# A change to a kernel

A Trainium2 kernel in raw Bass. Each change is traced through the code before it is run; then its result is given, and at the end why.

## The inputs

From the reference program:

~~~python
kernel_name = 'mk_prb_d1_jaxref_r8_260678'
_drawn_inputs = setup_inputs
def setup_inputs(seed: int=0):
    np.random.seed(seed)
    _w = jnp.asarray
    def _L0_attn_setup():
        import jax, jax.numpy as jnp
        import numpy as np
        DIM = 128
        HEADS = 16
        DIM_HEAD = 64
        SOFTCLAMP = 50.0
        def _rmsnorm(x, w):
            eps = jnp.finfo(x.dtype).eps
            var = jnp.mean(jnp.square(x), axis=-1, keepdims=True)
            return x * jax.lax.rsqrt(var + eps) * w
        def _head_rmsnorm(x, gamma):
            norm = jnp.linalg.norm(x, axis=-1, keepdims=True)
            normed = x / jnp.maximum(norm, 1e-12)
            scale = (gamma + 1.0) * DIM_HEAD ** 0.5
            return normed * scale[None, :, None, :]
        key = jax.random.key(seed)
        ks = jax.random.split(key, 7)
        b, n = (4, 256)
        di = HEADS * DIM_HEAD
        s = 0.02
        return {'tokens': jax.random.normal(ks[0], (b, n, DIM), dtype=jnp.float32), 'norm_w': jnp.ones((DIM,), dtype=jnp.float32), 'Wq': jax.random.normal(ks[1], (DIM, di), dtype=jnp.float32) * s, 'Wkv': jax.random.normal(ks[2], (DIM, 2 * di), dtype=jnp.float32) * s, 'Wo': jax.random.normal(ks[3], (di, DIM), dtype=jnp.float32) * s, 'q_gamma': jnp.zeros((HEADS, DIM_HEAD), dtype=jnp.float32), 'k_gamma': jnp.zeros((HEADS, DIM_HEAD), dtype=jnp.float32)}
    _L0_attn_in = _L0_attn_setup()
    def _L0_ffn_setup():
        import jax, jax.numpy as jnp
        import numpy as np
        LORA_DIM = 16
        LORA_TOKEN_INDEX = 1
        B, S, D, H = (4, 256, 128, 512)
        key = jax.random.key(seed)
        ks = jax.random.split(key, 6)
        x = jax.random.normal(ks[0], (B, S, D), dtype=jnp.float32)
        W1 = jax.random.normal(ks[1], (H, D), dtype=jnp.float32) * 0.02
        b1 = jnp.zeros((H,), dtype=jnp.float32)
        W2 = jax.random.normal(ks[2], (D, H), dtype=jnp.float32) * 0.02
        b2 = jnp.zeros((D,), dtype=jnp.float32)
        scale = jnp.asarray(0.001, dtype=jnp.float32)
        return {'x': x, 'W1': W1, 'b1': b1, 'W2': W2, 'b2': b2, 'scale': scale}
    _L0_ffn_in = _L0_ffn_setup()
    _d = {'L0_attn_tokens': _L0_attn_in['tokens'], 'L0_attn_norm_w': _L0_attn_in['norm_w'], 'L0_attn_Wq': _L0_attn_in['Wq'], 'L0_attn_Wkv': _L0_attn_in['Wkv'], 'L0_attn_Wo': _L0_attn_in['Wo'], 'L0_attn_q_gamma': _L0_attn_in['q_gamma'], 'L0_attn_k_gamma': _L0_attn_in['k_gamma'], 'L0_ffn_W1': _L0_ffn_in['W1'], 'L0_ffn_b1': _L0_ffn_in['b1'], 'L0_ffn_W2': _L0_ffn_in['W2'], 'L0_ffn_b2': _L0_ffn_in['b2'], 'L0_ffn_scale': _L0_ffn_in['scale']}
    _x0 = _d['L0_attn_tokens']
    _d['L0_attn_tokens'] = jax.random.normal(jax.random.fold_in(jax.random.key(seed), 1), (32, 256, 128), dtype=_x0.dtype)
    del _x0
    return _d
def setup_inputs(seed=0):
    import zlib
    import numpy as np
    out = dict(_drawn_inputs(seed))
    spreads = {'L0_attn_norm_w': (1.0, 0.6),
     'L0_attn_q_gamma': (0.0, 0.8),
     'L0_attn_k_gamma': (0.0, 0.8),
     'L0_ffn_b1': (0.0, 0.322),
     'L0_ffn_b2': (0.0, 0.1)}
    factors = {'L0_attn_Wq': 3.341, 'L0_attn_Wkv': 2.957, 'L0_attn_Wo': 2.948}
    for name, (base, spread) in spreads.items():
        noise = np.random.default_rng([zlib.crc32(name.encode()), seed]).standard_normal(out[name].shape)
        drawn = base * np.exp(spread * noise) if base else spread * noise
        out[name] = jnp.asarray(drawn.astype(out[name].dtype))
    for name, factor in factors.items():
        out[name] = (out[name] * factor).astype(out[name].dtype)
    return out
~~~

## The kernel

This version passes the check below. Parts that the changes do not touch are left out, as marked.

~~~python
from contextlib import ExitStack
import concourse.bass as bass
from concourse import mybir
F32 = mybir.dt.float32
F32R = mybir.dt.float32r
BF16 = mybir.dt.bfloat16
F16 = mybir.dt.float16
I32 = mybir.dt.int32
ALU = mybir.AluOpType
ACT = mybir.ActivationFunctionType
AX_X = mybir.AxisListType.X
P = 128
HEADS = 16
DH = 64
PAIRS = HEADS // 2
HIDDEN = 512
HC = HIDDEN // P
RANK = 4
BLOCK = 32
ROWS = 2 * BLOCK + 2 * RANK
SOFTCLAMP = 50.0
LN_EPS = 1e-5
RMS_EPS = 2.0 ** -23
NORM2_MIN = 1e-24
RSQRT_SEED = float(0x5F3759DF)
LIFT = 4.1588830833596715
AUX_BANKS = 3
AUX = [
    (1, "k", 0, 1), (1, "k", 1, 1), (1, "q", 2, 1),
    (2, "qkT", 4, 0), (2, "qkT", 5, 0),
    (3, "q", 3, 1), (3, "k", 2, 1),
    (4, "k", 3, 1), (4, "oT", 0, -1),
    (5, "oT", 1, -1), (5, "low", 0, 0),
    (6, "oT", 2, -1), (6, "v", 0, 1),
    (7, "oT", 3, -1), (7, "qkT", 6, 0),
    (8, "qkT", 7, 0), (8, "v", 1, 1),
    (9, "hid", 0, 0), (9, "hid", 1, 0),
    (10, "low", 1, 0),
    (11, "v", 2, 1), (11, "v", 3, 1), (11, "xhT", 0, 2),
    (12, "qkT", 0, 1), (12, "qkT", 1, 1),
    (13, "xnT", 0, 2),
    (14, "q", 0, 2), (14, "q", 1, 2),
    (15, "qkT", 2, 1), (15, "qkT", 3, 1),
]
assert len(AUX) % AUX_BANKS == 0
PER_BATCH = {"xhT": 1, "xnT": 1, "q": 4, "k": 4, "v": 4, "oT": 4, "low": 2, "qkT": 8, "hid": 2}
STAGE = {2: "turn", 1: "front", 0: "attn", -1: "back"}
SCORE_BANKS = 2
RING = 4
VALUES_LAG = 3
VECTOR_STEPS = [
    [("result",), ("sum", 0), ("select_rows",)],
    [("sum", 1), ("divide",), ("splits",)],
    [("splits",), ("select_low",)],
    [("divide",), ("splits",), ("sum", 2), ("norm_stats",)],
    [("sum", 3), ("sum", 4), ("normalise", 3, 0)],
    [("divide",), ("updates",), ("sum", 5)],
    [("sum", 6), ("splits",), ("sum", 7)],
    [("seed",), ("divide",), ("splits",)],
    [("splits",)],
    [("divide",), ("norm_apply",)],
    [("normalise", 0, 1), ("updates",)],
    [("splits",), ("divide",)],
    [("normalise", 1, 1), ("splits",)],
    [("divide",), ("normalise", 2, 1)],
    [("splits",)],
    [("splits",), ("divide",)],
]
POOL_STEPS = [
    [("lo",)],
    [("lo",)],
    [("lo",), ("square", 0)],
    [("lo",), ("square", 1)],
    [("lo",), ("square", 2)],
    [("lo",), ("square", 3)],
    [("lo",), ("rstd",)],
    [("lo",), ("newton", 0)],
    [("lo",), ("newton", 1)],
    [("lo",), ("newton", 2)],
    [("lo",), ("bias",)],
    [("lo",)],
    [("lo",)],
    [("lo",)],
    [("lo",)],
    [("lo",)],
]
SELECT_SLOT = 3
STORE_SLOT = 12
Y_PRODUCTS = {5: 4, 7: 2, 9: 3, 10: 6, 12: 2, 13: 5, 15: 2}
class Step:
    def __init__(self, half, odd, stages):
        self.half, self.odd, self.stages = half, odd, stages
        self.number = None if not isinstance(half, int) else 2 * half + odd
    def batch(self, ahead):
        m = self.odd + ahead
        return 2 * self.half + m, m % 2, self.half + m // 2
def stages_of(n, batches):
    out = set()
    if 0 <= n < batches:
        out.add("attn")
    if 0 <= n + 1 < batches:
        out.add("front")
    if 0 <= n + 2 < batches:
        out.add("turn")
        if n > -2:
            out.add("norm")
    if 0 <= n + 3 < batches:
        out.add("load")
    if 0 <= n - 1 < batches:
        out.add("back")
    if 0 <= n - 2 < batches:
        out.add("store")
    return out
def block_kernel(nc, tokens, norm_w, wq, wkv, wo, q_gamma, k_gamma, w1, b1, w2, b2, scale, out):
    batches, seq, dim = tokens.shape
    TT = seq // P
    assert dim == P and TT == 2 and wq.shape[1] == HEADS * DH and w1.shape[0] == HIDDEN and batches % 2 == 0
    QK = 2 * HEADS * DH
    QKV = QK + HEADS * DH
    with ExitStack() as ctx:
        def sb(name, shape, dt=F32):
            return ctx.enter_context(nc.sbuf_tensor(name, shape, dt))
        def sem(name):
            return ctx.enter_context(nc.semaphore(name))
        ps_scores = ctx.enter_context(nc.psum_tensor("ps_scores", [P, SCORE_BANKS, 512], F32))
        ps_o = ctx.enter_context(nc.psum_tensor("ps_o", [P, 2, 512], F32))
        ps_aux = ctx.enter_context(nc.psum_tensor("ps_aux", [P, AUX_BANKS, 512], F32))
        ps_y = ctx.enter_context(nc.psum_tensor("ps_y", [P, 512], F32))
        ident = sb("ident", [P, P])
# ... lines 130 to 151 left out
        rstd = sb("rstd", [P, 2, TT])
        xn = sb("xn", [P, 2, TT, P])
        xh = sb("xh", [P, TT, P])
        xnT = sb("xnT", [P, 2, seq])
        xhT_hi = sb("xhT_hi", [P, 2, seq], F32R)
        xhT_lo = sb("xhT_lo", [P, 2, seq], F32R)
        qk = sb("qk", [P, 2, TT, QK])
# ... lines 159 to 163 left out
        sq_k = sb("sq_k", [P, 2, 512])
# ... lines 165 to 167 left out
        rnorm = sb("rnorm", [P, TT * 2 * HEADS])
        newton_a = sb("newton_a", [P, TT * 2 * HEADS])
        newton_b = sb("newton_b", [P, TT * 2 * HEADS])
        heads_T = sb("heads_T", [P, PAIRS, 2, 2, seq], F16)
        v_hi = sb("v_hi", [P, 2, TT, HEADS, DH + 1], BF16)
        v_lo = sb("v_lo", [P, 2, TT, HEADS, DH], BF16)
        clamped = sb("clamped", [P, RING, TT * seq])
# ... lines 175 to 178 left out
        oT = sb("oT", [P, PAIRS, seq])
# ... lines 180 to 185 left out
        hid = sb("hid", [P, 2, HC, seq])
# ... lines 187 to 212 left out
        k_squared = sem("k_squared")
        norm2_made = sem("norm2_made")
        seed_made = sem("seed_made")
        newton_step = sem("newton_step")
        q_scaled = sem("q_scaled")
        qk_normed = sem("qk_normed")
        scores_done = sem("scores_done")
# ... lines 220 to 223 left out
        rden_made = sem("rden_made")
        o_normed = sem("o_normed")
        aux_filled = {k: sem(f"{k}_filled") for k in PER_BATCH}
        xT_hi_made = sem("xT_hi_made")
        xT_split = sem("xT_split")
        xnT_copied = sem("xnT_copied")
        k_copied = sem("k_copied")
        v_hi_made = sem("v_hi_made")
        v_split = sem("v_split")
        qkT_hi_made = sem("qkT_hi_made")
        qkT_split = sem("qkT_split")
        oT_copied = sem("oT_copied")
        sel_copied = sem("sel_copied")
        low_made = sem("low_made")
        weff_made = sem("weff_made")
        gelu_done = sem("gelu_done")
        y_filled = sem("y_filled")
        xb2_made = sem("xb2_made")
        y_added = sem("y_added")
        AUX_READ = {"xhT": (xT_split, 1), "xnT": (xnT_copied, 1), "q": (q_scaled, 1), "k": (k_copied, 1),
                    "v": (v_split, 1), "qkT": (qkT_split, 1),
                    "oT": (oT_copied, 1), "low": (weff_made, 1), "hid": (gelu_done, 2)}
        def wait(eng, s, value):
            if isinstance(value, int) and value <= 0:
                return
            eng.wait_ge(s, value)
# ... lines 250 to 260 left out
        def aux_tasks(st, slot, kinds):
            for i, (s, kind, k, ahead) in enumerate(AUX):
                if s == slot and kind in kinds and STAGE[ahead] in st.stages:
                    yield i, kind, k, ahead
        def head_of(st, slot, lag):
            ahead, head = (0, slot - lag) if slot >= lag else (-1, slot - lag + HEADS)
            there = "attn" if ahead == 0 else "back"
            return (ahead, head) if there in st.stages else None
        def run_all(eng, run):
            for n in range(-2, batches + 2):
                st = Step(n // 2, n % 2, stages_of(n, batches))
                st.before = stages_of(n - 1, batches)
                run(st)
        block = ctx.enter_context(nc.Block())
        @block.sync
        def _(sp):
            def x_of(b):
                return tokens[bass.ds(b, 1)].rearrange("o (t p) d -> p (o t) d", p=P)
# ... lines 279 to 293 left out
            def load_rows(st):
                b, par, _ = st.batch(1)
                normed, used = [v if isinstance(v, int) else sp.to_reg(v) for v in (b + 1, 3 * b)]
                sp.wait_ge(xn_made, normed)
                if isinstance(b, int) and b == 0:
                    sp.wait_ge(rows_cleared, 1)
                wait(sp, sel_copied, used)
                for j in range(2):
                    for at in range(0, ROWS, BLOCK):
                        sp.dma_start(sel_raw[at:at + 2 * RANK, j], xn[1 + j:4 * RANK + j:2, par, 0])\
                            .then_inc(rows_loaded, 16)
            def run(st):
                if "load" in st.stages:
                    b, par, _ = st.batch(3)
                    if not (isinstance(b, int) and b < 2):
                        wait(sp, xn_made, b - 1)
                        sp.dma_start(x_in[:, par], x_of(b)).then_inc(x_loaded[par], 16)
                if "attn" in st.stages:
                    b, par, _ = st.batch(0)
                    wait(sp, xb2_made, b - 1)
                    sp.dma_start(x_res[:, par], x_of(b)).then_inc(res_loaded[par], 16)
                for s in range(HEADS):
                    if "front" in st.stages and s == SELECT_SLOT:
                        load_rows(st)
                    if "store" in st.stages and s == STORE_SLOT:
                        b, par, _ = st.batch(-2)
                        wait(sp, y_added, b + 1)
                        sp.dma_start(out[bass.ds(b, 1)].rearrange("o (t p) d -> p (o t) d", p=P),
                                     y_sb[:, par]).then_inc(y_stored[par], 16)
# ... lines 323 to 326 left out
        def _(pe):
            def mm3(o, hi_l, lo_l, hi_r, lo_r, last=True):
                pe.matmul(o, hi_l, hi_r, start=True, stop=False)
                pe.matmul(o, hi_l, lo_r, start=False, stop=False)
                return pe.matmul(o, lo_l, hi_r, start=False, stop=last)
# ... lines 332 to 338 left out
            def aux(st, i, kind, k, ahead):
                wait_bank(pe, st, i)
                bank = ps_aux[:, i % AUX_BANKS, :]
                b, par, _ = st.batch(ahead)
                done = aux_filled[kind]
                if kind in ("xhT", "xnT"):
                    wait(pe, xn_made, b + 1)
                    for t in range(TT):
                        ins = pe.transpose(bank[:, t * P:(t + 1) * P], xh[:, t] if kind == "xhT" else xn[:, par, t],
                                           ident[:])
                elif kind in ("q", "k"):
                    t, c = k // 2, k % 2 + (0 if kind == "q" else 2)
                    if kind == "q" and k == 0:
                        if isinstance(b, int) and b == 0:
                            pe.wait_ge(w_split, 3)
                        wait(pe, xT_split, b + 1)
                    tok, col = slice(t * P, (t + 1) * P), slice(c * 512, (c + 1) * 512)
                    ins = mm3(bank, xhT_hi[:, par, tok], xhT_lo[:, par, tok], w_hi[:, col], w_lo[:, col])
                elif kind == "v":
                    t, c = k // 2, k % 2
                    tok, col = slice(t * P, (t + 1) * P), slice(QK + c * 512, QK + (c + 1) * 512)
                    ins = mm3(bank, xhT_hi[:, par, tok], xhT_lo[:, par, tok], w_hi[:, col], w_lo[:, col])
                elif kind == "qkT":
                    if k % 2 == 0:
                        wait(pe, qk_normed, 4 * b + k // 2 + 1)
                    for j in range(2):
                        for t in range(TT):
                            at = j * HEADS * DH + k * P
                            ins = pe.transpose(bank[:, (j * TT + t) * P:(j * TT + t + 1) * P],
                                               qk[:, par, t, at:at + P], ident[:])
                elif kind == "oT":
                    wait(pe, o_normed, PAIRS * b + 2 * k + 2)
                    for j in range(2):
                        for t in range(TT):
                            at = (2 * k + j) * P
                            ins = pe.transpose(bank[:, (j * TT + t) * P:(j * TT + t + 1) * P],
                                               o_sb[:, par, t, at:at + P], ident[:])
                elif kind == "low":
                    wait(pe, low_made, 2 * b + k + 1)
                    rows = low1[:].rearrange("p a b -> p (a b)") if k == 0 else low2[:].rearrange("p a b c -> p (a b c)")
                    ins = pe.matmul(bank, sel_rows[:, 1, :], rows, start=True, stop=True)
                elif kind == "hid":
                    if k == 0:
                        wait(pe, weff_made, 2 * b + 1)
                    for j in range(2):
                        ins = pe.matmul(bank[:, j * seq:(j + 1) * seq], w1_eff[:, 2 * k + j], xnT[:, par],
                                        start=True, stop=True)
                ins.then_inc(done, 1)
            def scores(st, pair):
                b, par, _ = st.batch(0)
                wait(pe, qkT_split, PAIRS * b + pair + 1)
                wait(pe, clamp_done, HEADS * b + 2 * pair)
                hi, lo, q, k = 0, 1, 0, 1
                for t in range(TT):
                    keys = slice(t * P, (t + 1) * P)
                    for i, (left, right) in enumerate(((hi, hi), (lo, hi), (hi, lo))):
                        for odd in range(2):
                            rows = slice(DH * odd, DH * odd + DH)
                            ins = pe.matmul(ps_scores[:, odd, t * seq:(t + 1) * seq],
                                            heads_T[rows, pair, left, k, keys], heads_T[rows, pair, right, q],
                                            start=(i == 0), stop=(i == 2))
                            if t == TT - 1 and i == 2:
                                ins.then_inc(scores_done, 1)
            def values(st, ahead, h):
                b, par, _ = st.batch(ahead)
# ... lines 404 to 439 left out
            def run(st):
                if st.number == 0:
                    pe.wait_ge(consts_loaded, 16 * 3)
                for s in range(HEADS):
                    if "attn" in st.stages and s % 2 == 0:
                        scores(st, s // 2)
                    for task in aux_tasks(st, s, PER_BATCH):
                        aux(st, *task)
                    if "back" in st.stages and s in Y_PRODUCTS:
                        result(st, sum(Y_PRODUCTS.get(i, 0) for i in range(s)), Y_PRODUCTS[s])
                    late = head_of(st, s, VALUES_LAG)
                    if late:
                        values(st, *late)
            run_all(pe, run)
        @block.scalar
        def _(act):
            def run(st):
                for s in range(HEADS):
                    if "attn" in st.stages:
                        b, par, _ = st.batch(0)
                        buf = s % RING
                        wait(act, scores_done, HEADS * b + s + 1)
                        wait(act, probs_done, HEADS * b + s + 1 - RING)
                        nc.scalar.activation(clamped[:, buf], ps_scores[:, s % SCORE_BANKS], ACT.Tanh).then_inc(clamp_done, 1)
                    late = head_of(st, s, 1)
                    if late:
                        ahead, h = late
                        b, par, _ = st.batch(ahead)
                        buf = h % RING
                        wait(act, clamp_done, HEADS * b + h + 1)
                        wait(act, attended, HEADS * b + h + 1 - RING)
                        nc.scalar.activation(probs[:, buf], clamped[:, buf], ACT.Exp, bias=LIFT,
                                             scale=SOFTCLAMP * DH ** -0.5).then_inc(probs_done, 1)
                    for i, kind, k, ahead in aux_tasks(st, s, ("xhT", "xnT", "q", "k", "v", "oT", "qkT", "hid")):
                        b, par, _ = st.batch(ahead)
                        bank = ps_aux[:, i % AUX_BANKS, :]
                        act.wait_ge(aux_filled[kind], PER_BATCH[kind] * b + k + 1)
                        if kind == "xhT":
                            nc.scalar.copy(xhT_hi[:, par], bank[:, 0:seq]).then_inc(xT_hi_made, 1)
                        elif kind == "xnT":
                            nc.scalar.copy(xnT[:, par], bank[:, 0:seq]).then_inc(xnT_copied, 1)
                        elif kind == "q":
                            wait(act, norm2_made, 8 * (b - 1) + 4 * (k // 2) + k % 2 + 1)
                            nc.scalar.activation(sq_q[:, k], bank, ACT.Square).then_inc(q_squared, 1)
                        elif kind == "k":
                            if k == 0:
                                wait(act, aux_filled["qkT"], PAIRS * (b - 1))
                            t, c = k // 2, 2 + k % 2
                            nc.scalar.copy(qk[:, par, t, c * 512:(c + 1) * 512], bank).then_inc(k_copied, 1)
                        elif kind == "v":
                            if k == 0:
                                wait(act, attended, HEADS * (b - 1))
                            t, c = k // 2, k % 2
                            nc.scalar.copy(v_hi[:, par, t, 8 * c:8 * c + 8, 0:DH],
                                           bank.rearrange("p (h d) -> p h d", d=DH)).then_inc(v_hi_made, 1)
                        elif kind == "oT":
                            nc.scalar.copy(oT[:, 2 * k:2 * k + 2], bank.rearrange("p (j t) -> p j t", j=2))\
                                .then_inc(oT_copied, 1)
                        elif kind == "qkT":
                            nc.scalar.copy(heads_T[:, k, 0].rearrange("p j t -> p (j t)"), bank)\
                                .then_inc(qkT_hi_made, 1)
                        elif kind == "hid":
                            for j in range(2):
                                c = 2 * k + j
                                nc.scalar.activation(hid[:, par, c], bank[:, j * seq:(j + 1) * seq], ACT.Gelu,
                                                     bias=b1_col[:, c:c + 1]).then_inc(gelu_done, 1)
            for c in range(3):
                part = slice(c * HEADS * DH, (c + 1) * HEADS * DH)
                act.wait_ge(w_scaled, c + 1)
                nc.scalar.copy(w_hi[:, part], w_raw[:, part]).then_inc(w_hi_made, 1)
            act.wait_ge(ffn_turned, 1)
            nc.scalar.copy(b1_col[:], ps_o[:, 0, 0:HC]).then_inc(ffn_copied, 1)
# ... lines 512 to 516 left out
        def _(dve):
            v = nc.vector
            v.memset(v_hi[:, :, :, :, DH:DH + 1], 1.0)
            def norm_stats(st):
                b, par, half = st.batch(2)
                dve.wait_ge(x_loaded[par], 16 * (half + 1))
                for t in range(TT):
                    v.bn_stats(stats[:, t], x_in[:, par, t]).then_inc(stats_made, 1)
            def norm_var(st):
                b, par, _ = st.batch(2)
                dve.wait_ge(stats_made, 2 * b + 2)
                v.memset(scratch[:], 0.0)
                for t in range(TT):
                    v.bn_aggr(mean_var[:, t], stats[:, t]).then_inc(meanvar_made, 1)
            def norm_eps(st):
                b, par, _ = st.batch(2)
                dve.wait_ge(meanvar_made, 2 * b + 2)
                v.tensor_scalar(var_eps[:, 0], mean_var[:, :, 1], LN_EPS, None, ALU.add).then_inc(vareps_made, 1)
                v.tensor_scalar(var_eps[:, 1], mean_var[:, :, 1], 1.0 + RMS_EPS, RMS_EPS * LN_EPS,
                                ALU.mult, ALU.add).then_inc(vareps_made, 1)
            def norm_apply(st):
                b, par, _ = st.batch(2)
                dve.wait_ge(rstd_made, b + 1)
                wait(dve, aux_filled["xhT"], b)
                wait(dve, aux_filled["xnT"], b - 1)
                wait(dve, rows_loaded, 16 * 6 * (b - 1))
                for j in range(2):
                    for t in range(TT):
                        o = xn[:, par, t] if j == 0 else xh[:, t]
                        ins = v.tensor_scalar(o, x_in[:, par, t], mean_var[:, t, 0:1], rstd[:, j, t:t + 1],
                                              ALU.subtract, ALU.mult)
                ins.then_inc(xn_made, 1)
            def xT_lo(st, bank):
                b, par, _ = st.batch(2)
                dve.wait_ge(xT_hi_made, b + 1)
                v.tensor_tensor(xhT_lo[:, par], bank[:, 0:seq], xhT_hi[:, par].bitcast(F32), ALU.subtract).then_inc(xT_split, 1)
            def sum_squares(st, k):
                b, _, _ = st.batch(1)
                t, c = k // 4, k % 4
                if c < 2:
                    squares = sq_q[:, 2 * t + c]
                    dve.wait_ge(q_squared, 4 * b + 2 * t + c + 1)
                else:
                    squares = sq_k[:, c - 2]
                    dve.wait_ge(k_squared, 4 * b + 2 * t + c - 1)
                v.tensor_reduce(norm2[:, 8 * k:8 * k + 8], squares.rearrange("p (h d) -> p h d", d=DH),
                                AX_X, ALU.add).then_inc(norm2_made, 1)
            def rsqrt_safe(st):
                b, _, _ = st.batch(1)
                dve.wait_ge(norm2_made, 8 * b + 8)
                v.tensor_scalar(norm2_safe[:], norm2[:], NORM2_MIN, None, ALU.max).then_inc(seed_made, 1)
            def rsqrt_seed(st):
                b, _, _ = st.batch(1)
                dve.wait_ge(seed_made, 3 * b + 1)
                wait(dve, qk_normed, 4 * b)
                v.tensor_scalar(minus_half_norm2[:], norm2[:], NORM2_MIN, -0.5, ALU.max, ALU.mult).then_inc(seed_made, 1)
                v.tensor_scalar(rnorm[:].bitcast(I32), norm2_safe[:].bitcast(I32), -0.5, RSQRT_SEED,
                                ALU.mult, ALU.add).then_inc(seed_made, 1)
            def normalise(st, c, ahead):
                b, par, _ = st.batch(ahead)
                if c == 0:
                    dve.wait_ge(newton_step, 12 * b + 12)
                    dve.wait_ge(q_scaled, 4 * b + 4)
                    dve.wait_ge(k_copied, 4 * b + 4)
                part = qk[:, par].rearrange("p t (j n) -> p (t j) n", j=2)[:, :, c * 4 * DH:(c + 1) * 4 * DH]\
                    .rearrange("p a (h d) -> p a h d", d=DH)
                r = rnorm[:].rearrange("p (a h) -> p a h", h=HEADS)[:, :, 4 * c:4 * c + 4]
                v.tensor_tensor(part, part, r.unsqueeze(3).to_broadcast([P, 2 * TT, 4, DH]), ALU.mult)\
                    .then_inc(qk_normed, 1)
            def divide(st, ahead, pair):
                b, par, _ = st.batch(ahead)
                got = ps_o[:, pair % 2, 0:4 * (DH + 1)].rearrange("p (a d) -> p a d", d=DH + 1)
                dve.wait_ge(attended, HEADS * b + 2 * pair + 2)
                v.reciprocal(rden[:, pair % 2], got[:, :, DH]).then_inc(rden_made, 1)
                dve.wait_ge(rden_made, PAIRS * b + pair + 1)
                if pair == 0:
                    wait(dve, aux_filled["oT"], 4 * (b - 1))
                v.tensor_tensor(o_sb[:, par, :, pair * P:(pair + 1) * P].rearrange("p t (j d) -> p t j d", d=DH),
                                got[:, :, 0:DH].rearrange("p (t j) d -> p t j d", j=2),
                                rden[:, pair % 2].rearrange("p (t j) -> p t j", j=2).unsqueeze(3)
                                .to_broadcast([P, TT, 2, DH]), ALU.mult).then_inc(o_normed, 1)
# ... lines 598 to 604 left out
            def aux(st, i, kind, k, ahead):
                b, par, _ = st.batch(ahead)
                bank = ps_aux[:, i % AUX_BANKS, :]
                if kind == "xhT":
                    xT_lo(st, bank)
                elif kind == "q":
                    dve.wait_ge(q_squared, 4 * b + k + 1)
                    if k == 0:
                        wait(dve, aux_filled["qkT"], PAIRS * (b - 1))
                    t, c = k // 2, k % 2
                    v.tensor_tensor(qk[:, par, t, c * 512:(c + 1) * 512], bank, g_bc[:, c * 512:(c + 1) * 512],
                                    ALU.mult).then_inc(q_scaled, 1)
                elif kind == "v":
                    dve.wait_ge(v_hi_made, 4 * b + k + 1)
                    t, c = k // 2, k % 2
                    v.tensor_tensor(v_lo[:, par, t, 8 * c:8 * c + 8], bank.rearrange("p (h d) -> p h d", d=DH),
                                    v_hi[:, par, t, 8 * c:8 * c + 8, 0:DH], ALU.subtract).then_inc(v_split, 1)
                elif kind == "qkT":
                    dve.wait_ge(qkT_hi_made, PAIRS * b + k + 1)
                    v.tensor_tensor(heads_T[:, k, 1].rearrange("p j t -> p (j t)"), bank,
                                    heads_T[:, k, 0].rearrange("p j t -> p (j t)"), ALU.subtract)\
                        .then_inc(qkT_split, 1)
                elif kind == "low":
                    dve.wait_ge(aux_filled["low"], 2 * b + k + 1)
                    if k == 1:
                        wait(dve, y_filled, b - 1)
                    o, base = (w1_eff[:], w1T) if k == 0 else (w2_eff[:, par], w2T)
                    v.scalar_tensor_tensor(o, bank.rearrange("p (c n) -> p c n", c=HC), scale_col[:, 0:1], base[:],
                                           ALU.mult, ALU.add)\
                        .then_inc(weff_made, 1)
# ... lines 635 to 653 left out
            def product_of_scales():
                dve.wait_ge(gammas_loaded, 16 * 2)
                v.tensor_scalar(g_raw, g_raw, 1.0, None, ALU.add).then_inc(gammas_made, 1)
                dve.wait_ge(gammas_made, 1)
                v.scalar_tensor_tensor(g_bc[:], g_raw[:, 0], DH / SOFTCLAMP, g_raw[:, 1],
                                       ALU.mult, ALU.mult).then_inc(gammas_made, 1)
            def run(st):
                if st.number == 0:
                    dve.wait_ge(consts_loaded, 16 * 3)
                for s in range(HEADS):
                    tasks = list(aux_tasks(st, s, ("xhT", "q", "v", "qkT", "low")))
                    for what, *k in VECTOR_STEPS[s]:
                        if what == "updates":
                            for task in tasks:
                                if task[1] == "low":
                                    aux(st, *task)
                        elif what == "splits":
                            for task in tasks:
                                if task[1] != "low":
                                    aux(st, *task)
                        elif what == "divide":
                            late = head_of(st, s, VALUES_LAG + 1)
                            if late and late[1] % 2 == 1:
                                divide(st, late[0], late[1] // 2)
                        elif what == "result" and "store" in st.stages:
                            result(st)
                        elif what == "select_rows" and "attn" in st.stages:
                            select_rows(st)
                        elif what == "select_low" and "attn" in st.stages:
                            select_low(st)
                        elif what == "sum" and "front" in st.stages:
                            sum_squares(st, *k)
                        elif what == "seed" and "front" in st.stages:
                            rsqrt_safe(st)
                            rsqrt_seed(st)
                        elif what == "normalise" and STAGE[k[1]] in st.stages:
                            normalise(st, *k)
                        elif what == "norm_stats" and "norm" in st.stages:
                            norm_stats(st)
                            norm_var(st)
                            norm_eps(st)
                        elif what == "norm_apply" and "norm" in st.stages:
                            norm_apply(st)
# ... lines 697 to 716 left out
        def _(pool):
# ... lines 718 to 746 left out
            def square(st, k):
                b, par, _ = st.batch(1)
                t, c = k // 2, 2 + k % 2
                part = qk[:, par, t, c * 512:(c + 1) * 512]
                pool.wait_ge(k_copied, 4 * b + k + 1)
                wait(pool, norm2_made, 8 * b + 4 * t + c - 3)
                g.tensor_tensor(sq_k[:, k % 2], part, part, ALU.mult).then_inc(k_squared, 1)
            def newton(st, turn):
                b, _, _ = st.batch(1)
                if turn == 0:
                    pool.wait_ge(seed_made, 3 * b + 3)
                n = 12 * b + 4 * turn
                def after(k):
                    wait(pool, newton_step, n + k)
                after(0)
                g.tensor_tensor(newton_a[:], rnorm[:], rnorm[:], ALU.mult).then_inc(newton_step, 1)
                after(1)
                g.tensor_tensor(newton_b[:], newton_a[:], minus_half_norm2[:], ALU.mult).then_inc(newton_step, 1)
                after(2)
                g.tensor_tensor(newton_a[:], newton_b[:], newton_c[:], ALU.add).then_inc(newton_step, 1)
                after(3)
                g.tensor_tensor(rnorm[:], rnorm[:], newton_a[:], ALU.mult).then_inc(newton_step, 1)
# ... lines 769 to 780 left out
            def run(st):
                if st.number == 0:
                    pool.wait_ge(consts_loaded, 16 * 3)
                for s in range(HEADS):
                    for what, *k in POOL_STEPS[s]:
                        if what == "lo":
                            late = head_of(st, s, 1)
                            if late:
                                lo_part(st, *late)
                        elif what == "square" and "front" in st.stages:
                            square(st, *k)
                        elif what == "newton" and "front" in st.stages:
                            newton(st, *k)
                        elif what == "bias" and "back" in st.stages:
                            add_bias(st)
                        elif what == "rstd" and "norm" in st.stages:
                            norm_rstd(st)
            run_all(pool, run)
_INS = ["L0_attn_tokens", "L0_attn_norm_w", "L0_attn_Wq", "L0_attn_Wkv", "L0_attn_Wo", "L0_attn_q_gamma",
        "L0_attn_k_gamma", "L0_ffn_W1", "L0_ffn_b1", "L0_ffn_W2", "L0_ffn_b2", "L0_ffn_scale"]
def kernel(**inputs):
# ... lines 802 to 807 left out
    for name in _INS:
# ... lines 809 to 812 left out
        args.append(nc.dram_tensor(f"in_{name}_dram", a.shape, _mybir.dt.from_np(a.dtype), kind="ExternalInput").ap())
    shape = tuple(inputs["L0_attn_tokens"].shape)
    out = nc.dram_tensor("out_0_dram", shape, _mybir.dt.float32, kind="ExternalOutput").ap()
# ... lines 816 to 819 left out
~~~

## The check

Each version is built for the chip and then run in the instruction-level simulator with its race detector on. The run must end, and the outputs must be finite and agree with the reference within bounds. A version can fail by a data race, a semaphore race, a deadlock, NaN or inf, wrong values, a read of memory that it has not written, or a refusal by the build. The simulator fills memory that was never written with NaN and refuses most reads of bytes that still belong to an earlier tile. The race detector takes semaphore waits and drains, with what follows from them, as order. Queue order serves between TensorE's matmuls and transposes, except in the row-tile case below; on another engine it does not order a compute instruction's write after an earlier compute instruction's read, whatever the distance. It also counts as data races, when nothing orders them, two engines on one PSUM bank and 32-partition quadrant, reads included; two matmuls from different row tiles of one tiling mode into one bank and quadrant; and two Pool instructions in which different Q7 cores both read or both write the same 16 partitions, the cores being counted from each operand's start partition. A wait on an engine's compute instruction covers its earlier compute instructions. Most reads of SBUF or PSUM bytes last written under another tensor's name are refused, padding included.

## Change 1, to the kernel above

~~~diff
--- before.py
+++ after.py
@@ -26,67 +26,67 @@
 LIFT = 4.1588830833596715
 AUX_BANKS = 3
 AUX = [
-    (1, "k", 0, 1), (1, "k", 1, 1), (1, "q", 2, 1),
-    (2, "qkT", 4, 0), (2, "qkT", 5, 0),
-    (3, "q", 3, 1), (3, "k", 2, 1),
-    (4, "k", 3, 1), (4, "oT", 0, -1),
-    (5, "oT", 1, -1), (5, "low", 0, 0),
-    (6, "oT", 2, -1), (6, "v", 0, 1),
-    (7, "oT", 3, -1), (7, "qkT", 6, 0),
-    (8, "qkT", 7, 0), (8, "v", 1, 1),
+    (1, "q", 2, 1), (1, "q", 3, 1),
+    (2, "oT", 0, -1), (2, "oT", 1, -1),
+    (3, "k", 2, 1), (3, "k", 3, 1),
+    (4, "oT", 2, -1),
+    (5, "v", 0, 1), (5, "v", 1, 1),
+    (6, "oT", 3, -1), (6, "low", 0, 0),
+    (7, "v", 2, 1), (7, "v", 3, 1),
     (9, "hid", 0, 0), (9, "hid", 1, 0),
     (10, "low", 1, 0),
-    (11, "v", 2, 1), (11, "v", 3, 1), (11, "xhT", 0, 2),
-    (12, "qkT", 0, 1), (12, "qkT", 1, 1),
-    (13, "xnT", 0, 2),
-    (14, "q", 0, 2), (14, "q", 1, 2),
-    (15, "qkT", 2, 1), (15, "qkT", 3, 1),
+    (11, "xT", 0, 2),
+    (13, "q", 0, 2), (13, "q", 1, 2),
+    (15, "k", 0, 2), (15, "k", 1, 2),
 ]
 assert len(AUX) % AUX_BANKS == 0
-PER_BATCH = {"xhT": 1, "xnT": 1, "q": 4, "k": 4, "v": 4, "oT": 4, "low": 2, "qkT": 8, "hid": 2}
+PER_BATCH = {"xT": 1, "q": 4, "k": 4, "v": 4, "oT": 4, "low": 2, "hid": 2}
+CHUNKS = 4
 STAGE = {2: "turn", 1: "front", 0: "attn", -1: "back"}
 SCORE_BANKS = 2
 RING = 4
 VALUES_LAG = 3
 VECTOR_STEPS = [
-    [("result",), ("sum", 0), ("select_rows",)],
-    [("sum", 1), ("divide",), ("splits",)],
-    [("splits",), ("select_low",)],
-    [("divide",), ("splits",), ("sum", 2), ("norm_stats",)],
-    [("sum", 3), ("sum", 4), ("normalise", 3, 0)],
-    [("divide",), ("updates",), ("sum", 5)],
-    [("sum", 6), ("splits",), ("sum", 7)],
-    [("seed",), ("divide",), ("splits",)],
-    [("splits",)],
+    [("result",), ("normalise", 3, 0)],
+    [("divide",), ("splits",), ("sum", 0)],
+    [("sum", 1), ("halves", 3, 0), ("sum", 4)],
+    [("divide",), ("sum", 5), ("select_rows",)],
+    [("select_low",), ("sum", 2), ("sum", 3)],
+    [("divide",), ("splits",)],
+    [("updates",), ("sum", 6), ("sum", 7), ("seed",)],
+    [("divide",), ("splits",)],
+    [("norm_stats",)],
     [("divide",), ("norm_apply",)],
     [("normalise", 0, 1), ("updates",)],
-    [("splits",), ("divide",)],
-    [("normalise", 1, 1), ("splits",)],
-    [("divide",), ("normalise", 2, 1)],
-    [("splits",)],
-    [("splits",), ("divide",)],
+    [("divide",), ("splits",), ("halves", 0, 1)],
+    [("normalise", 1, 1), ("halves", 1, 1)],
+    [("divide",), ("splits",)],
+    [("normalise", 2, 1), ("halves", 2, 1)],
+    [("divide",)],
 ]
 POOL_STEPS = [
+    [("lo",), ("square", 0)],
+    [("lo",), ("square", 1)],
     [("lo",)],
     [("lo",)],
-    [("lo",), ("square", 0)],
-    [("lo",), ("square", 1)],
     [("lo",), ("square", 2)],
     [("lo",), ("square", 3)],
-    [("lo",), ("rstd",)],
+    [("lo",)],
     [("lo",), ("newton", 0)],
     [("lo",), ("newton", 1)],
     [("lo",), ("newton", 2)],
+    [("lo",), ("rstd",)],
     [("lo",), ("bias",)],
     [("lo",)],
     [("lo",)],
     [("lo",)],
     [("lo",)],
-    [("lo",)],
 ]
-SELECT_SLOT = 3
+HALF_STEPS = {0: (3, 0), 11: (0, 1), 12: (1, 1), 14: (2, 1)}
+TURN_STEPS = {3: (3, 0), 12: (0, 1), 13: (1, 1), 15: (2, 1)}
+SELECT_SLOT = 1
 STORE_SLOT = 12
-Y_PRODUCTS = {5: 4, 7: 2, 9: 3, 10: 6, 12: 2, 13: 5, 15: 2}
+Y_PRODUCTS = {4: 4, 6: 4, 8: 4, 10: 3, 11: 2, 12: 4, 14: 3}
 class Step:
     def __init__(self, half, odd, stages):
         self.half, self.odd, self.stages = half, odd, stages
@@ -168,7 +168,8 @@
         rnorm = sb("rnorm", [P, TT * 2 * HEADS])
         newton_a = sb("newton_a", [P, TT * 2 * HEADS])
         newton_b = sb("newton_b", [P, TT * 2 * HEADS])
-        heads_T = sb("heads_T", [P, PAIRS, 2, 2, seq], F16)
+        halves16 = sb("halves16", [P, 2, 2, PAIRS // CHUNKS, TT * 2, P], F16)
+        heads_T = sb("heads_T", [P, 2, PAIRS, TT, 2, P], F16)
         v_hi = sb("v_hi", [P, 2, TT, HEADS, DH + 1], BF16)
         v_lo = sb("v_lo", [P, 2, TT, HEADS, DH], BF16)
         clamped = sb("clamped", [P, RING, TT * seq])
@@ -224,14 +225,14 @@
         rden_made = sem("rden_made")
         o_normed = sem("o_normed")
         aux_filled = {k: sem(f"{k}_filled") for k in PER_BATCH}
-        xT_hi_made = sem("xT_hi_made")
         xT_split = sem("xT_split")
         xnT_copied = sem("xnT_copied")
         k_copied = sem("k_copied")
         v_hi_made = sem("v_hi_made")
         v_split = sem("v_split")
-        qkT_hi_made = sem("qkT_hi_made")
-        qkT_split = sem("qkT_split")
+        half_hi_made = sem("half_hi_made")
+        half_lo_made = sem("half_lo_made")
+        heads_turned = [sem(f"heads_turned{c}") for c in range(CHUNKS)]
         oT_copied = sem("oT_copied")
         sel_copied = sem("sel_copied")
         low_made = sem("low_made")
@@ -240,8 +241,8 @@
         y_filled = sem("y_filled")
         xb2_made = sem("xb2_made")
         y_added = sem("y_added")
-        AUX_READ = {"xhT": (xT_split, 1), "xnT": (xnT_copied, 1), "q": (q_scaled, 1), "k": (k_copied, 1),
-                    "v": (v_split, 1), "qkT": (qkT_split, 1),
+        AUX_READ = {"xT": (xT_split, 1), "q": (q_scaled, 1), "k": (k_copied, 1),
+                    "v": (v_split, 1),
                     "oT": (oT_copied, 1), "low": (weff_made, 1), "hid": (gelu_done, 2)}
         def wait(eng, s, value):
             if isinstance(value, int) and value <= 0:
@@ -266,6 +267,9 @@
             ahead, head = (0, slot - lag) if slot >= lag else (-1, slot - lag + HEADS)
             there = "attn" if ahead == 0 else "back"
             return (ahead, head) if there in st.stages else None
+        def chunk_of(par, c):
+            return qk[:, par].rearrange("p t (j n) -> p (t j) n", j=2)[:, :, c * 4 * DH:(c + 1) * 4 * DH]\
+                .rearrange("p b (a n) -> p a b n", n=P)
         def run_all(eng, run):
             for n in range(-2, batches + 2):
                 st = Step(n // 2, n % 2, stages_of(n, batches))
@@ -302,6 +306,14 @@
                     for at in range(0, ROWS, BLOCK):
                         sp.dma_start(sel_raw[at:at + 2 * RANK, j], xn[1 + j:4 * RANK + j:2, par, 0])\
                             .then_inc(rows_loaded, 16)
+            def turn_heads(st, c, ahead):
+                b, _, _ = st.batch(ahead)
+                wait(sp, scores_done, HEADS * (b - 1) + 4 * c + 4)
+                for half, made in enumerate((half_hi_made, half_lo_made)):
+                    sp.wait_ge(made, CHUNKS * b + c + 1)
+                    sp.dma_start(heads_T[:, half, 2 * c:2 * c + 2].rearrange("p a t j n -> p (a t j) n"),
+                                 halves16[:, c % 2, half].rearrange("p a b n -> p (a b n)"),
+                                 transpose=True).then_inc(heads_turned[c], 16)
             def run(st):
                 if "load" in st.stages:
                     b, par, _ = st.batch(3)
@@ -315,6 +327,8 @@
                 for s in range(HEADS):
                     if "front" in st.stages and s == SELECT_SLOT:
                         load_rows(st)
+                    if s in TURN_STEPS and STAGE[TURN_STEPS[s][1]] in st.stages:
+                        turn_heads(st, *TURN_STEPS[s])
                     if "store" in st.stages and s == STORE_SLOT:
                         b, par, _ = st.batch(-2)
                         wait(sp, y_added, b + 1)
@@ -341,11 +355,12 @@
                 bank = ps_aux[:, i % AUX_BANKS, :]
                 b, par, _ = st.batch(ahead)
                 done = aux_filled[kind]
-                if kind in ("xhT", "xnT"):
+                if kind == "xT":
                     wait(pe, xn_made, b + 1)
                     for t in range(TT):
-                        ins = pe.transpose(bank[:, t * P:(t + 1) * P], xh[:, t] if kind == "xhT" else xn[:, par, t],
-                                           ident[:])
+                        pe.transpose(bank[:, t * P:(t + 1) * P], xh[:, t], ident[:])
+                    for t in range(TT):
+                        ins = pe.transpose(bank[:, seq + t * P:seq + (t + 1) * P], xn[:, par, t], ident[:])
                 elif kind in ("q", "k"):
                     t, c = k // 2, k % 2 + (0 if kind == "q" else 2)
                     if kind == "q" and k == 0:
@@ -358,14 +373,6 @@
                     t, c = k // 2, k % 2
                     tok, col = slice(t * P, (t + 1) * P), slice(QK + c * 512, QK + (c + 1) * 512)
                     ins = mm3(bank, xhT_hi[:, par, tok], xhT_lo[:, par, tok], w_hi[:, col], w_lo[:, col])
-                elif kind == "qkT":
-                    if k % 2 == 0:
-                        wait(pe, qk_normed, 4 * b + k // 2 + 1)
-                    for j in range(2):
-                        for t in range(TT):
-                            at = j * HEADS * DH + k * P
-                            ins = pe.transpose(bank[:, (j * TT + t) * P:(j * TT + t + 1) * P],
-                                               qk[:, par, t, at:at + P], ident[:])
                 elif kind == "oT":
                     wait(pe, o_normed, PAIRS * b + 2 * k + 2)
                     for j in range(2):
@@ -386,16 +393,16 @@
                 ins.then_inc(done, 1)
             def scores(st, pair):
                 b, par, _ = st.batch(0)
-                wait(pe, qkT_split, PAIRS * b + pair + 1)
+                if pair % 2 == 0:
+                    wait(pe, heads_turned[pair // 2], 32 * (b + 1))
                 wait(pe, clamp_done, HEADS * b + 2 * pair)
                 hi, lo, q, k = 0, 1, 0, 1
                 for t in range(TT):
-                    keys = slice(t * P, (t + 1) * P)
                     for i, (left, right) in enumerate(((hi, hi), (lo, hi), (hi, lo))):
                         for odd in range(2):
                             rows = slice(DH * odd, DH * odd + DH)
                             ins = pe.matmul(ps_scores[:, odd, t * seq:(t + 1) * seq],
-                                            heads_T[rows, pair, left, k, keys], heads_T[rows, pair, right, q],
+                                            heads_T[rows, left, pair, t, k], heads_T[rows, right, pair, :, q],
                                             start=(i == 0), stop=(i == 2))
                             if t == TT - 1 and i == 2:
                                 ins.then_inc(scores_done, 1)
@@ -470,20 +477,19 @@
                         wait(act, attended, HEADS * b + h + 1 - RING)
                         nc.scalar.activation(probs[:, buf], clamped[:, buf], ACT.Exp, bias=LIFT,
                                              scale=SOFTCLAMP * DH ** -0.5).then_inc(probs_done, 1)
-                    for i, kind, k, ahead in aux_tasks(st, s, ("xhT", "xnT", "q", "k", "v", "oT", "qkT", "hid")):
+                    for i, kind, k, ahead in aux_tasks(st, s, ("xT", "q", "k", "v", "oT", "hid")):
                         b, par, _ = st.batch(ahead)
                         bank = ps_aux[:, i % AUX_BANKS, :]
                         act.wait_ge(aux_filled[kind], PER_BATCH[kind] * b + k + 1)
-                        if kind == "xhT":
-                            nc.scalar.copy(xhT_hi[:, par], bank[:, 0:seq]).then_inc(xT_hi_made, 1)
-                        elif kind == "xnT":
-                            nc.scalar.copy(xnT[:, par], bank[:, 0:seq]).then_inc(xnT_copied, 1)
+                        if kind == "xT":
+                            nc.scalar.copy(xhT_hi[:, par], bank[:, 0:seq])
+                            nc.scalar.copy(xnT[:, par], bank[:, seq:2 * seq]).then_inc(xnT_copied, 1)
                         elif kind == "q":
                             wait(act, norm2_made, 8 * (b - 1) + 4 * (k // 2) + k % 2 + 1)
                             nc.scalar.activation(sq_q[:, k], bank, ACT.Square).then_inc(q_squared, 1)
                         elif kind == "k":
                             if k == 0:
-                                wait(act, aux_filled["qkT"], PAIRS * (b - 1))
+                                wait(act, half_lo_made, CHUNKS * (b - 1))
                             t, c = k // 2, 2 + k % 2
                             nc.scalar.copy(qk[:, par, t, c * 512:(c + 1) * 512], bank).then_inc(k_copied, 1)
                         elif kind == "v":
@@ -495,14 +501,17 @@
                         elif kind == "oT":
                             nc.scalar.copy(oT[:, 2 * k:2 * k + 2], bank.rearrange("p (j t) -> p j t", j=2))\
                                 .then_inc(oT_copied, 1)
-                        elif kind == "qkT":
-                            nc.scalar.copy(heads_T[:, k, 0].rearrange("p j t -> p (j t)"), bank)\
-                                .then_inc(qkT_hi_made, 1)
                         elif kind == "hid":
                             for j in range(2):
                                 c = 2 * k + j
                                 nc.scalar.activation(hid[:, par, c], bank[:, j * seq:(j + 1) * seq], ACT.Gelu,
                                                      bias=b1_col[:, c:c + 1]).then_inc(gelu_done, 1)
+                    if s in HALF_STEPS and STAGE[HALF_STEPS[s][1]] in st.stages:
+                        c, ahead = HALF_STEPS[s]
+                        b, par, _ = st.batch(ahead)
+                        act.wait_ge(qk_normed, CHUNKS * b + c + 1)
+                        wait(act, heads_turned[(c + 2) % CHUNKS], 32 * (b + c // 2))
+                        nc.scalar.copy(halves16[:, c % 2, 0], chunk_of(par, c)).then_inc(half_hi_made, 1)
             for c in range(3):
                 part = slice(c * HEADS * DH, (c + 1) * HEADS * DH)
                 act.wait_ge(w_scaled, c + 1)
@@ -537,8 +546,7 @@
             def norm_apply(st):
                 b, par, _ = st.batch(2)
                 dve.wait_ge(rstd_made, b + 1)
-                wait(dve, aux_filled["xhT"], b)
-                wait(dve, aux_filled["xnT"], b - 1)
+                wait(dve, aux_filled["xT"], b)
                 wait(dve, rows_loaded, 16 * 6 * (b - 1))
                 for j in range(2):
                     for t in range(TT):
@@ -548,7 +556,7 @@
                 ins.then_inc(xn_made, 1)
             def xT_lo(st, bank):
                 b, par, _ = st.batch(2)
-                dve.wait_ge(xT_hi_made, b + 1)
+                dve.wait_ge(xnT_copied, b + 1)
                 v.tensor_tensor(xhT_lo[:, par], bank[:, 0:seq], xhT_hi[:, par].bitcast(F32), ALU.subtract).then_inc(xT_split, 1)
             def sum_squares(st, k):
                 b, _, _ = st.batch(1)
@@ -583,6 +591,11 @@
                 r = rnorm[:].rearrange("p (a h) -> p a h", h=HEADS)[:, :, 4 * c:4 * c + 4]
                 v.tensor_tensor(part, part, r.unsqueeze(3).to_broadcast([P, 2 * TT, 4, DH]), ALU.mult)\
                     .then_inc(qk_normed, 1)
+            def halves(st, c, ahead):
+                b, par, _ = st.batch(ahead)
+                dve.wait_ge(half_hi_made, CHUNKS * b + c + 1)
+                v.tensor_tensor(halves16[:, c % 2, 1], chunk_of(par, c), halves16[:, c % 2, 0], ALU.subtract)\
+                    .then_inc(half_lo_made, 1)
             def divide(st, ahead, pair):
                 b, par, _ = st.batch(ahead)
                 got = ps_o[:, pair % 2, 0:4 * (DH + 1)].rearrange("p (a d) -> p a d", d=DH + 1)
@@ -605,12 +618,12 @@
             def aux(st, i, kind, k, ahead):
                 b, par, _ = st.batch(ahead)
                 bank = ps_aux[:, i % AUX_BANKS, :]
-                if kind == "xhT":
+                if kind == "xT":
                     xT_lo(st, bank)
                 elif kind == "q":
                     dve.wait_ge(q_squared, 4 * b + k + 1)
                     if k == 0:
-                        wait(dve, aux_filled["qkT"], PAIRS * (b - 1))
+                        wait(dve, half_hi_made, CHUNKS * (b - 1))
                     t, c = k // 2, k % 2
                     v.tensor_tensor(qk[:, par, t, c * 512:(c + 1) * 512], bank, g_bc[:, c * 512:(c + 1) * 512],
                                     ALU.mult).then_inc(q_scaled, 1)
@@ -619,11 +632,6 @@
                     t, c = k // 2, k % 2
                     v.tensor_tensor(v_lo[:, par, t, 8 * c:8 * c + 8], bank.rearrange("p (h d) -> p h d", d=DH),
                                     v_hi[:, par, t, 8 * c:8 * c + 8, 0:DH], ALU.subtract).then_inc(v_split, 1)
-                elif kind == "qkT":
-                    dve.wait_ge(qkT_hi_made, PAIRS * b + k + 1)
-                    v.tensor_tensor(heads_T[:, k, 1].rearrange("p j t -> p (j t)"), bank,
-                                    heads_T[:, k, 0].rearrange("p j t -> p (j t)"), ALU.subtract)\
-                        .then_inc(qkT_split, 1)
                 elif kind == "low":
                     dve.wait_ge(aux_filled["low"], 2 * b + k + 1)
                     if k == 1:
@@ -661,7 +669,7 @@
                 if st.number == 0:
                     dve.wait_ge(consts_loaded, 16 * 3)
                 for s in range(HEADS):
-                    tasks = list(aux_tasks(st, s, ("xhT", "q", "v", "qkT", "low")))
+                    tasks = list(aux_tasks(st, s, ("xT", "q", "v", "low")))
                     for what, *k in VECTOR_STEPS[s]:
                         if what == "updates":
                             for task in tasks:
@@ -686,6 +694,8 @@
                         elif what == "seed" and "front" in st.stages:
                             rsqrt_safe(st)
                             rsqrt_seed(st)
+                        elif what == "halves" and STAGE[k[1]] in st.stages:
+                            halves(st, *k)
                         elif what == "normalise" and STAGE[k[1]] in st.stages:
                             normalise(st, *k)
                         elif what == "norm_stats" and "norm" in st.stages:
~~~

### Trace

1. Hunks in order.
 - Tables: `AUX` shrinks to 21 entries over 3 `ps_aux` banks. `xhT`/`xnT` merge into `xT`, the `qkT` kind goes, and `VECTOR_STEPS`, `POOL_STEPS`, `SELECT_SLOT` and `Y_PRODUCTS` are reordered. `HALF_STEPS`, `TURN_STEPS` and `CHUNKS` are new.
 - Buffers: `halves16` (F16, 8 KiB per partition) is added; `heads_T` is re-laid at the same 16 KiB.
 - Semaphores: `half_hi_made`, `half_lo_made` and four `heads_turned` replace `xT_hi_made`, `qkT_hi_made` and `qkT_split`.
 - SP: `load_rows` moves to slot 1; `turn_heads` issues transposing DMAs.
 - PE: `xT` fills 512 columns of one bank; `scores` waits on `heads_turned`.
 - ACT: two copies for `xT`, a half copy per chunk, new wait before `k`.
 - DVE: `halves`, new waits in `norm_apply`, `xT_lo` and `q`.

2. Tables. 21 % 3 = 0. Indices give q2 bank 0, q3 bank 1, oT0 bank 2, and so on to k1 index 20 bank 2. `Y_PRODUCTS` sums to 4+4+4+3+2+4+3 = 24, as the old 4+2+3+6+2+5+2 did. Every q, v and xT slot (1, 5, 7, 11, 13) has `splits`, and both low slots (6, 10) have `updates`. The body of `wait_bank` is left out, so its formula is not judged.

3. Merged `xT`. Is `xhT_hi` covered although its copy carries no increment? The next ACT copy increments `xnT_copied`, and a wait on it covers the earlier instruction. `xT_lo` waits `dve.wait_ge(xnT_copied, b + 1)`, then increments `xT_split`, which PE awaits before q0. The read of `xnT` by `hid` comes later on PE, so it is covered too. Four 128-column fp32 transposes fill 2 KiB, exactly one bank.

4. Shapes of the new path. `chunk_of` gives [128, 2, 4, 128]; `halves16[:, c % 2, half]` matches. The source flattens to [128, 1024] and the destination to [128, 8, 128], with (pair, t, j) order on both sides. `scores` takes [64, 128] keys and [64, 2, 128] queries, 256 output columns. The Trainium skill asks of a DMA transpose an HWDGE issuer, an SBUF destination, a 2-byte dtype and a partition count that is a multiple of 16. `sp.dma_start(... transpose=True)` on F16 with 128 partitions meets these, and SP is the only transposing stream printed. The 8 KiB of growth cannot be totalled because many allocations are left out.

5. Reuse of `halves16`. Chunk 0 of batch b overwrites chunk 2 of batch b-1: ACT waits `heads_turned[2]` at 32*b. Chunk 2 waits `heads_turned[0]` at 32*(b+1), and chunk 3 likewise on index 1. Each chunk gets two DMAs of 16 per batch, so the counts are whole batches. DVE's write of half 1 follows `half_hi_made`, hence those waits.

6. Reuse of `heads_T`. `wait(sp, scores_done, HEADS * (b - 1) + 4 * c + 4)` is exactly heads 4c to 4c+3 of the previous batch. PE's reads follow 32*(b+1). The next increments on that semaphore need these scores first, so no later increment can satisfy an earlier wait.

7. Reuse of `qk`. ACT's k0 for batch b waits `half_lo_made` at 4*(b-1), all reads through batch b-2. DVE's q0 waits only `half_hi_made`; is DVE's own earlier read in `halves(3, 0)` ordered? q0 also waits `q_squared` from ACT slot 13. ACT had waited for head 12's scores, whose PE wait on `heads_turned[3]` needs `half_lo_made` through SP. The chain closes it.

8. Possible deadlock: DVE slot 9 `norm_apply` waits `rstd_made`, which Pool now makes in slot 10. Pool's slot 10 needs newton (seed at DVE slot 6) and head 9's probabilities. ACT gets there with `attended` for head 5, from PE slot 8, whose `ps_o` bank needs only pair 0's divide at DVE slot 5. `norm_stats` is in slot 8. Nothing printed leads back to DVE slot 9, so no cycle shows. SP slot 1 waits `sel_copied`, made by DVE around slot 3, which does not await SP's slot 3 turn.

9. Reordered sums. The DVE order per batch was 0,1,2,3,4,5,6,7. It is now sum 0 (slot 1), 1 and 4 (slot 2), 5 (slot 3), 2 and 3 (slot 4), 6 and 7 (slot 6). Each increments `norm2_made` by one. Do waits on its count still mean the right sum?
 - ACT q0, q1: 8*(b-1)+1 and +2 are sums 0 and 1, still first and second. q2, q3: +5 and +6, while sums 4 and 5 are now third and fourth; stronger than needed.
 - Pool `square` k=0: 4*0+2-3 gives 8b-1, seventh of the previous batch, sum 6; correct. k=1: 8b, sum 7; correct.
 - Pool `square` k=2: t=1, c=2, so 8b+3. Formerly the third sum was sum 2. Now the third is sum 4.
 - Pool `square` k=3: 8b+4, now sum 5 instead of sum 3.

10. Consequence for `sq_k`. `square(2)` writes `sq_k[:, 0]`; sum 2 reads `sq_k[:, c - 2]` with c=2, the same bytes, holding `square(0)`. For b=0 at n=-1: the wait of 3 is met by sums 0, 1, 4, while sum 2 is still ahead of DVE. `square(3)` over sum 3 on `sq_k[:, 1]` is the same with 4.

11. Could another wait order them? `square(2)` also has `pool.wait_ge(k_copied, 4 * b + k + 1)`. That is ACT's copy of k2 at slot 3, behind PE's fill, whose bank 1 was last read by q3 at DVE slot 1. Nothing there reaches DVE slot 4. In step -1 there is no attn or back stage, so `head_of` yields nothing and `lo_part` is not called. Sum 2's own wait, `k_squared` at 4b+1, orders only its read after `square(0)`. The write by Pool and the read by DVE are therefore unordered.

12. Forecast: the half and turn path closes, but the stale count in `square` leaves a Pool write of `sq_k` unordered against DVE's sums 2 and 3, from the first front step in every batch. The detector should report a data race before the possibly damaged key norms reach an output. A build objection to the transposing DMA is the lesser risk.

Verdict before the run: it fails with a data race (chance of passing: 4 in 100).

### Result

The version failed with a data race.

~~~text
RaceCondition: Single-core race (core 0)
WRITE(sq_k) without proper synchronization with prior op READ(sq_k) which is DVE instruction #30, but this WRITE is only synchronized with DVE instructions through #28.
Prior Instruction I-20469 : DVE TensorReduce wait:S[k_squared]>=1 out=[dt.float32@norm2_set+16:[[64, 128], [1, 8]]] in=[dt.float32@sq_k_set:[[1024, 128], [64, 8], [1, 64]]] op=AluOpType.add axis=AxisListType.X  update:S[norm2_made]++1
Current Instruction I-24434 :  PL TensorTensor wait:S[norm2_made]>=3 out=[dt.float32@sq_k_set:[[1024, 128], [1, 512]]] in=[dt.float32@qk_set+3072:[[8192, 128], [1, 512]], dt.float32@qk_set+3072:[[8192, 128], [1, 512]]] op=AluOpType.mult  update:S[k_squared]++1
~~~

## Trying a fix

Steps 9 to 11 found this: DVE #30, writing `norm2_set+16`, is sum 2 reading `sq_k_set`; Pool's `qk_set+3072` write is `square(2)`, whose `S[norm2_made]>=3` reaches only DVE #28. Sums 2 and 3 are now fifth and sixth, so `square` must count 8*b+5 and 8*b+6.

~~~diff
--- before.py
+++ after.py
@@ -760,5 +760,5 @@
                 part = qk[:, par, t, c * 512:(c + 1) * 512]
                 pool.wait_ge(k_copied, 4 * b + k + 1)
-                wait(pool, norm2_made, 8 * b + 4 * t + c - 3)
+                wait(pool, norm2_made, 8 * b + 6 * t + c - 3)
                 g.tensor_tensor(sq_k[:, k % 2], part, part, ALU.mult).then_inc(k_squared, 1)
             def newton(st, turn):
~~~

With t=1 the wait becomes 8*b+5 for `square(2)` and 8*b+6 for `square(3)`, the increments of sums 2 and 3; with t=0 it stays 8*b-1 and 8*b. Both sums need only `square(0)` and `square(1)`, which Pool issues earlier, so no cycle shows. ACT's counts on `norm2_made` remain sufficient. The remaining risk is a fault hidden by the early stop: the transposing DMA, reuse of `qk` or `halves16`, or a left-out wait. Chance of passing: 82 in 100.

The patched version passed the check.

The run confirms the two new counts and shows no fault hidden behind the first; the patched version was not run on a chip. The patch cures the fault: `square(2)` and `square(3)` now follow the sums that read `sq_k`. It adds no more order than those two reads need, and gives up no part of the change. ACT's waits before q2 and q3 stay stronger than needed, which is not a fault. In the message `qk_set+3072` is what `square(2)` reads; its write goes to `sq_k_set`. The two sums also stand in DVE's queue behind work such as `select_rows` and `select_low`, whose bodies are left out, so that no cycle goes through these rests on the run having ended.

## Why change 1 failed

The deciding rule is in the code: a count wait names a position in the increment order, not an instruction. Before the change the sums ran 0 to 7 in order, so the third and fourth increments stood for the two reads of `sq_k`, and `wait(pool, norm2_made, 8 * b + 4 * t + c - 3)` protected them. A chip could be harmed too: the Trainium skill's architecture page calls unsynchronised concurrent access a real hazard.

The trace in hindsight. Steps 9 and 10 decided it. The message shows `square(2)` at b=0 alone; for `square(3)` and for step 12's "in every batch" only the arithmetic of the counts speaks, and step 11 looked for other order in step -1 only.

The passing run of the patched version bears out, for the simulator, step 4's transposing DMAs, step 7's `qk` reuse and step 8's answer on a deadlock. Steps 2 and 8 rested partly on the left-out `wait_bank`, `lo_part`, `values` and `select_rows`.

To carry over. When a change reorders instructions that increment one shared semaphore, recompute for every wait on it which instruction the awaited count now stands for, including waits on other engines that the diff does not touch.
